# A change to a kernel

A Trainium2 kernel in Tile for eight cores. Each change is traced through the code before it is run; then its result is given, and at the end why.

## The inputs

From the reference program:

~~~python
kernel_name = 'mk_decoder_postln_d1_seqx_r4_f38077'
~~~

The reference program's inputs, by name, type and shape, before any split over the cores:

~~~text
x: bfloat16 [1, 2048, 256]
ctx_768: bfloat16 [1, 1601, 192]
L0_attn_Wr: bfloat16 [1024, 256]
L0_attn_br: bfloat16 [1024]
L0_attn_Wk: bfloat16 [1024, 256]
L0_attn_bk: bfloat16 [1024]
L0_attn_Wv: bfloat16 [1024, 256]
L0_attn_bv: bfloat16 [1024]
L0_attn_Wo: bfloat16 [256, 1024]
L0_attn_bo: bfloat16 [256]
L0_attn_time_decay: bfloat16 [1024]
L0_attn_U: bfloat16 [1024]
L0_xattn_ln1_g: bfloat16 [256]
L0_xattn_ln1_b: bfloat16 [256]
L0_xattn_ln2_g: bfloat16 [192]
L0_xattn_ln2_b: bfloat16 [192]
L0_xattn_Wq: bfloat16 [256, 256]
L0_xattn_bq: bfloat16 [256]
L0_xattn_Wk: bfloat16 [192, 256]
L0_xattn_bk: bfloat16 [256]
L0_xattn_Wv: bfloat16 [192, 256]
L0_xattn_bv: bfloat16 [256]
L0_xattn_Wo: bfloat16 [256, 256]
L0_xattn_bo: bfloat16 [256]
L0_ffn_w1: bfloat16 [1024, 256]
L0_ffn_conv_w: bfloat16 [1024, 1, 3]
L0_ffn_conv_b: bfloat16 [1024]
L0_ffn_w2: bfloat16 [256, 1024]
~~~

## The kernel

This version passes the check below. Parts that the changes do not touch are left out, as marked.

~~~python
import math
import concourse.tile as tile
from concourse import bass, mybir
from concourse.masks import make_identity
from concourse.replica_groups import get_cc_xor_peer_info
AF = mybir.ActivationFunctionType
ALU = mybir.AluOpType
AX = mybir.AxisListType
F32 = mybir.dt.float32
BF = mybir.dt.bfloat16
F16 = mybir.dt.float16
CORES = ("core_a", "core_b", "hbm")
EPS = 1e-5
_E = math.exp(-1.0 / 12.0)
EPS_R = _E / 2.0
EPS_K = _E + 0.3 * 1.0 / 11.0
EPS_V = _E
E_LO = math.exp(-20.0)
E_HI = math.exp(10.0)
RND = 1536.0
def input_shard_spec():
    return {
        "L0_ffn_w1": (CORES, None),
        "L0_ffn_conv_w": (CORES, None, None),
        "L0_ffn_w2": (None, CORES),
    }
def kernel(tc, ins, outs):
    nc = tc.nc
    G = [list(range(8))]
# ... lines 30 to 32 left out
    S = 1601
    ET = mybir.EngineType
    with tc.sbuf_pool(name="sb", bufs=1) as sb, tc.psum_pool(name="ps", bufs=8) as psp, tc.manual_schedule(
        engines={ET.PE, ET.DVE, ET.Activation, ET.SP, ET.Pool}
    ):
        def st(shape, dt, name):
            return sb.tile(shape, dt, name=name)
        def bank(shape, dt=F32):
            return psp.tile(shape, dt, name="b", tag="b")
# ... lines 42 to 51 left out
        ones = st([128, 512], BF, "ones")
# ... lines 53 to 61 left out
        wq = st([128, 2, 256], BF, "wq")
        wqT = st([128, 2, 256], BF, "wqT")
        wkxT = st([128, 2, 256], BF, "wkxT")
        wvxT = st([128, 2, 192], BF, "wvxT")
        wvx = st([128, 2, 256], BF, "wvx")
        wox = st([128, 2, 256], BF, "wox")
# ... lines 68 to 78 left out
        idb = st([128, 128], BF, "idb")
# ... lines 80 to 90 left out
        def crows(full, last):
            val = (pid_g < 6) * (pid_g * 256 + (full - last)) + last
            return nc.s_assert_within(val, 0, last, skip_runtime_bounds_check_because=why)
# ... lines 94 to 99 left out
        w2s = st([128, 2, 128], BF, "w2s")
# ... lines 101 to 114 left out
        brow = st([1, 1536], BF, "brow")
# ... lines 116 to 118 left out
        scratch = bank([128, 512])
        def spin(n, w=376):
            for _ in range(n):
                pe.matmul(scratch[:, 72 : 72 + w], lhsT=ones[:, 0:128], rhs=ones[:, 0:w], start=True, stop=True)
# ... lines 123 to 125 left out
        ones32 = st([128, 128], F32, "ones32")
# ... lines 127 to 134 left out
        bvo = st([128, 256], BF, "bvo")
# ... lines 136 to 175 left out
        def interp(o, e, lo, hi):
            v.scalar_tensor_tensor(o[:, :, lo:hi], xd[:, :, lo:hi], float(e), xT[:, :, bass.ds(xo + (2 + lo), hi - lo)], op0=ALU.mult, op1=ALU.add)
        v.tensor_tensor(xd[:], xT[:, :, bass.ds(xo, 256)], xT[:, :, bass.ds(xo + 2, 256)], op=ALU.subtract)
        interp(xk, EPS_K, 0, 128)
        v.tensor_scalar(rows[:], rows[:], k8[:, 6:7], None, op0=ALU.max)
        interp(xk, EPS_K, 128, 256)
        interp(xv, EPS_V, 0, 128)
        v.tensor_scalar(lw[:], ioi[:], k8[:, 3:4], k8[:, 4:5], op0=ALU.mult, op1=ALU.add)
        interp(xv, EPS_V, 128, 256)
        eu = st([128, 2, 1024], BF, "eu")
# ... lines 186 to 192 left out
        def k_mm(i):
            for b in range(2):
                zk[i, b] = bank([128, 512])
                for c in range(2):
                    pe.matmul(zk[i, b][:], lhsT=xk[:, c, tsl[i]], rhs=wkT[:, c, bsl[b]], start=(c == 0), stop=False)
            for b in range(2):
                r = slice(32 * b, 32 * b + 5)
                pe.matmul(zk[i, b][:], lhsT=lk[r, :], rhs=rows[r, bsl[b]], start=False, stop=True)
        def w_mm(i):
            for b in range(2):
                r = slice(32 * b, 32 * b + 5)
                pe.matmul(zk[i, b][:], lhsT=lw[r, tsl[i]], rhs=rows[r, bsl[b]], start=False, stop=True, skip_group_check=True)
        def v_mm(i):
            for b in range(2):
                zv[i, b] = bank([128, 512])
                for c in range(2):
                    pe.matmul(zv[i, b][:], lhsT=xv[:, c, tsl[i]], rhs=wvT[:, c, bsl[b]], start=(c == 0), stop=False)
            for b in range(2):
                r = slice(32 * b, 32 * b + 5)
                pe.matmul(zv[i, b][:], lhsT=lv[r, :], rhs=rows[r, bsl[b]], start=False, stop=True)
        def clip(t, i):
            v.tensor_scalar(t[:, i, :], t[:, i, :], E_HI, E_LO, op0=ALU.min, op1=ALU.max)
        cst = st([128, 2, 6], F32, "cst")
        cmv = st([128, 2, 2], F32, "cmv")
# ... lines 217 to 226 left out
        for i in range(2):
            v.bn_stats(cst[:, i, :], c_nat[:, i, :])
        for i in range(2):
            v.bn_aggr(cmv[:, i, :], cst[:, i, :])
        clip(eu, 0)
        v.tensor_scalar(cve[:], cmv[:, :, 1], EPS, None, op0=ALU.add)
        g.tensor_tensor(crs[:], cve[:], neghalf[:], op=ALU.pow)
        tri = st([128, 256], BF, "tri")
# ... lines 235 to 239 left out
        w_mm(1)
        a.copy(vv[:, 0, bsl[0]], zv[0, 0][:])
        v_mm(1)
        for i in range(2):
            for b in range(2):
                a.activation(ee[:, i, bsl[b]], zk[i, b][:], AF.Exp)
        a.copy(vv[:, 1, bsl[0]], zv[1, 0][:])
        interp(xr, EPS_R, 0, 256)
        clip(eu, 1)
        v.tensor_copy(vv[:, 0, bsl[1]], zv[0, 1][:])
        xc = st([128, 2, 256], BF, "xc")
        for i in range(2):
            v.tensor_scalar(xc[:, i, 0:192], c_nat[:, i, :], cmv[:, i, 0:1], crs[:, i : i + 1], op0=ALU.subtract, op1=ALU.mult)
        v.tensor_copy(xc[:, :, 192:256], xc[:, :, 128:192])
        v.tensor_reduce(tots[:, 16:17], w1s[:], axis=AX.X, op=ALU.add, apply_absolute_value=True)
        v.tensor_reduce(tots[:, 17:18], w2s[:].rearrange("p c h -> p (c h)"), axis=AX.X, op=ALU.add, apply_absolute_value=True)
        g.tensor_tensor(euv[:, 0, :], eu[:, 0, :], vv[:, 0, :], op=ALU.mult)
        clip(ee, 0)
# ... lines 258 to 263 left out
        def totals(q, src):
            for j in range(8):
                for i in range(2):
                    pe.matmul(
                        ptot[:, q * 8 + j : q * 8 + j + 1], lhsT=src[:, i, j * 128 : (j + 1) * 128], rhs=ones[:, 0:1],
                        start=(i == 0), stop=(i == 1),
                    )
        for j in range(0, 8, 2):
            if j == 6:
                totals(1, ee)
                totals(0, ev)
            z = bank([128, 2, 256])
            for h in range(2):
                js = slice((j + h) * 128, (j + h + 1) * 128)
                for c in range(2):
                    pe.matmul(z[:, h, :], lhsT=wrT[:, c, js], rhs=xr[:, c, :], start=(c == 0), stop=False)
                pe.matmul(z[:, h, :], lhsT=brr[:, js], rhs=ones[:, 0:256], start=False, stop=True)
            a.activation(sig[:, j : j + 2, :], z[:], AF.Tanh, scale=0.5)
        tot_all = st([128, 8, 18], F32, "tot_all")
        ctxT_all = st([128, 8, 512], BF, "ctxT_all")
        vp_all = st([128, 8, 514], BF, "vp_all")
        w1_all = st([128, 8, 768], BF, "w1_all")
        w2_all = st([128, 8, 256], BF, "w2_all")
        hl_all = st([128, 8, 4], BF, "hl_all")
        fin_all = [[st([128, 4, 256], BF, "fin_all%d%d" % (i, h)) for h in range(2)] for i in range(2)]
        v.tensor_copy(tots[:, 0:16], ptot)
        pct = bank([128, 2, 256], BF)
        for i in range(2):
            for c in range(2):
                pe.transpose(pct[:, c, i * 128 : (i + 1) * 128], xc[:, i, c * 128 : (c + 1) * 128], idb[:])
        a.preload_act_table_set("natural_log_exp_and_others")
        with tc.collective(
            replica_groups=G,
            shared_outs=[tot_all[:], ctxT_all[:], vp_all[:], w1_all[:], w2_all[:], hl_all[:]] + [f[:] for fs in fin_all for f in fs],
            sems=11,
        ) as cc:
            def allgather(dst, src, k):
                inc = cc.remote_dma_broadcast_einops(dst[:], src, remote_sem=cc.sems[k], repeat="R p f -> S p R f")
                cc.wait_inc(cc.sems[k], inc, acquire=[dst[:]])
            def peer(arm, rank):
                return get_cc_xor_peer_info(arm.logical - arm.logical % 8 + rank, rank, node_id_4=arm.node_id_4)
            sent = []
            def gather0(i, src, o):
                for arm in tc.SwitchCoreId([ET.Pool, ET.SP]):
# ... lines 308 to 314 left out
                    if rank == 0:
                        for h in range(2):
                            n = sum(bin(peer(arm, 4 * h + r).peer_dma_mask).count("1") for r in range(4))
                            cc.wait_inc(cc.sems[6 + 2 * i + h], n, acquire=[fin_all[i][h][:]])
                            sp.dma_start(out=o[:, 4 * h : 4 * h + 4, :], in_=fin_all[i][h][:])
                    sent.append(src)
                    n = bin(p.peer_dma_mask).count("1")
                    if i:
                        cc.wait_inc(done, 2 * n, acquire_for_writing=[sent[0], src], block_collective=True)
            allgather(tot_all, tots[:], 0)
            ab = []
            def ab_mm(j):
                js = slice(j * 128, (j + 1) * 128)
                t = bank([128, 2, 256])
                ab.append(t)
                for q, s1, s2 in ((1, ee, eu), (0, ev, euv)):
                    pe.matmul(t[:, q, :], lhsT=s1[:, 0, js], rhs=tri[:], start=True, stop=False)
                    pe.matmul(t[:, q, 128:256], lhsT=s1[:, 1, js], rhs=tri[:, 0:128], start=False, stop=False)
                    pe.matmul(t[:, q, 0:128], lhsT=s2[:, 0, js], rhs=idb[:], start=False, stop=False)
                    pe.matmul(t[:, q, 128:256], lhsT=s2[:, 1, js], rhs=idb[:], start=False, stop=True)
            cols = st([128, 12], F32, "cols")
            colb = st([128, 12], BF, "colb")
            ctxT = st([128, 2, 256], BF, "ctxT")
            tv = st([128, 4], BF, "tv")
            mw = st([128, 2, 256], BF, "mw")
            g2s = st([128, 2], F32, "g2s")
            us = st([128, 2], F32, "us")
            tmp = st([128, 16, 8], F32, "tmp")
            base = st([128, 16], F32, "base")
            wsum = st([128, 2], F32, "wsum")
            G1, B1, BQ, BV, G2, B2 = 0, 2, 4, 6, 8, 10
            v.tensor_tensor(euv[:, 1, :], eu[:, 1, :], vv[:, 1, :], op=ALU.mult)
            v.tensor_copy(ctxT[:], pct[:])
            allgather(ctxT_all, ctxT[:].rearrange("p c k -> p (c k)"), 1)
            ab_mm(0)
            ab_mm(1)
# ... lines 351 to 354 left out
            )
            v.tensor_reduce(base[:], tmp[:], axis=AX.X, op=ALU.add)
            v.tensor_reduce(wsum[:], tot_all[:, :, 16:18].rearrange("p r f -> p f r"), axis=AX.X, op=ALU.add)
            v.tensor_scalar(
                sig[:].rearrange("p j t -> p (j t)"), sig[:].rearrange("p j t -> p (j t)"), 0.5, 0.5, op0=ALU.mult, op1=ALU.add
            )
            lnB = st([128, 8, 256], F32, "lnB")
            rB = st([128, 8, 256], BF, "rB")
            rs = st([128, 8, 256], BF, "rs")
            P = st([128, 8, 256], BF, "P")
            def wo_mm(j):
                for i in range(2):
                    pe.matmul(
                        po[:, i, :], lhsT=P[:, j, tsl[i]], rhs=woT[:, j, :], start=False, stop=(j == 7), skip_group_check=True
                    )
            def ln_b(h):
                a.activation(lnB[:, h, :], ab[h][:, 1, :], AF.Ln, bias=base[:, 8 + h : 9 + h], scale=1.0)
            def exp_b(j):
                a.activation(rB[:, j : j + 2, :], lnB[:, j : j + 2, :], AF.Exp, scale=-1.0)
            def p_calc(j):
                v.tensor_tensor(rs[:, j : j + 2, :], rB[:, j : j + 2, :], sig[:, j : j + 2, :], op=ALU.mult)
                for h in (j, j + 1):
                    v.scalar_tensor_tensor(P[:, h, :], ab[h][:, 0, :], base[:, h : h + 1], rs[:, h, :], op0=ALU.add, op1=ALU.mult)
            pt = scratch[:, 452:456]
            pu = scratch[:, 456:458]
            pws = scratch[:, 450:452]
            wm = st([128, 2], F32, "wm")
            wi = st([128, 2], F32, "wi")
            pcb = scratch[:, 488:500].bitcast(BF)[:, 0:12]
            pe.transpose(pcb, vecB[:], idb[0:12, 0:12])
            po = bank([128, 2, 256])
            for i in range(2):
                pe.matmul(po[:, i, :], lhsT=ones[0:1, 0:128], rhs=brow[:, 0:256], start=(i == 0), stop=False, skip_group_check=True)
            for h in range(8):
                ln_b(h)
                if h > 0 and h % 2 == 0:
                    exp_b(h - 2)
                    p_calc(h - 2)
            exp_b(6)
            wo_mm(0)
            wo_mm(1)
            pwv = bank([128, 2, 192], BF)
            for e in range(2):
                es_ = slice(e * 128, (e + 1) * 128)
                for c in range(2):
                    pe.transpose(pwv[:, e, c * 128 : c * 128 + (128, 64)[c]], wvx[0 : (128, 64)[c], c, es_], idb[0 : (128, 64)[c], 0 : (128, 64)[c]])
            wo_mm(2)
            wo_mm(3)
            v.tensor_copy(cols[:], pcb)
            v.tensor_copy(colb[:], pcb)
            pwk = bank([128, 2, 192], BF)
            pwq = bank([128, 2, 256], BF)
            for e in range(2):
                es_ = slice(e * 128, (e + 1) * 128)
                for c in range(2):
                    pe.transpose(pwk[:, e, c * 96 : (c + 1) * 96], wkx[:, c, es_], idb[0:96, 0:96])
            wo_mm(4)
            wo_mm(5)
            for e in range(2):
                es_ = slice(e * 128, (e + 1) * 128)
                for c in range(2):
                    pe.transpose(pwq[:, e, c * 128 : (c + 1) * 128], wq[:, c, es_], idb[:])
            for e in range(2):
                for c in range(2):
                    pe.matmul(pt[:, e : e + 1], lhsT=wq[:, c, e * 128 : (e + 1) * 128], rhs=colb[:, B1 + c : B1 + c + 1], start=(c == 0), stop=(c == 1))
                pe.matmul(pt[:, 2 + e : 3 + e], lhsT=wvx[:, 0, e * 128 : (e + 1) * 128], rhs=colb[:, B2 : B2 + 1], start=True, stop=False)
                pe.matmul(pt[:, 2 + e : 3 + e], lhsT=wvx[0:64, 1, e * 128 : (e + 1) * 128], rhs=colb[0:64, B2 + 1 : B2 + 2], start=False, stop=True)
            pe.matmul(pws, lhsT=ones32[:], rhs=wsum[:], start=True, stop=True)
            a.copy(wvxT[:], pwv[:])
            a.copy(wkxT[:, :, 0:192], pwk[:])
            a.copy(wkxT[:, :, 192:256], pwk[:, :, 128:192])
            a.copy(wqT[:], pwq[:])
            p_calc(6)
            v.tensor_tensor(tv[:], pt, cols[:, BQ : BQ + 4], op=ALU.add)
            v.tensor_scalar(wm[:], pws, 1.0 / 262144.0, 1e-5, op0=ALU.mult, op1=ALU.max)
            v.reciprocal(wi[:], wm[:])
            v.tensor_scalar(g2s[:], cols[:, G2 : G2 + 2], 1.0 / 16.0, None, op0=ALU.mult)
            wo_mm(6)
            wo_mm(7)
            for c in range(2):
                for e in range(2):
                    pe.matmul(pu[:, c : c + 1], lhsT=wkxT[:, e, c * 128 : (c + 1) * 128], rhs=tv[:, e : e + 1], start=(e == 0), stop=(e == 1))
            pm = bank([128, 2, 256])
            for c in range(2):
                for e in range(2):
                    pe.matmul(pm[:, c, :], lhsT=wqT[:, e, c * 128 : (c + 1) * 128], rhs=wkxT[:, e, :], start=(e == 0), stop=(e == 1))
            pw = bank([128, 2, 256])
            for e in range(2):
                pe.matmul(pw[:, 0, :], lhsT=wvxT[:, e, 0:128], rhs=wox[:, e, :], start=(e == 0), stop=(e == 1))
            for e in range(2):
                pe.matmul(pw[0:64, 1, :], lhsT=wvxT[:, e, 128:192], rhs=wox[:, e, :], start=(e == 0), stop=(e == 1))
            pbv = bank([1, 256])
            for e in range(2):
                pe.matmul(pbv[:], lhsT=tv[:, 2 + e : 3 + e], rhs=wox[:, e, :], start=(e == 0), stop=False)
            pe.matmul(pbv[:], lhsT=ones[0:1, 0:1], rhs=brow[:, 256:512], start=False, stop=True)
            for c in range(2):
                a.activation(mw[:, c, :], pm[:, c, :], AF.Identity, scale=cols[:, G1 + c : G1 + c + 1])
            a.activation(wvo[:, 0, :], pw[:, 0, :], AF.Identity, scale=cols[:, G2 : G2 + 1])
            a.activation(wvo[0:64, 1, :], pw[0:64, 1, :], AF.Identity, scale=cols[0:64, G2 + 1 : G2 + 2])
            a.copy(bvo[0:1, :], pbv[:])
            def vp_mm(i):
                pe.matmul(pvp[:, i, :], lhsT=ctxT[:, 0, tsl[i]], rhs=wvo[:, 0, :], start=True, stop=False)
                pe.matmul(pvp[:, i, :], lhsT=ctxT[:, 1, tsl[i]], rhs=wvo[:, 1, :], start=False, stop=False)
                pe.matmul(pvp[:, i, :], lhsT=ones[:, 0:128], rhs=bvo[:], start=False, stop=True)
            def stats(r, name):
                s6 = st([128, 6], F32, name + "s6")
                mv = st([128, 2], F32, name + "mv")
                v.bn_stats(s6[:], r)
                v.bn_aggr(mv[:], s6[:])
                return mv
            wir = st([1, 128], BF, "wir")
            x1 = st([128, 2, 256], F32, "x1")
            x1hT = [st([128, 2, 128], BF, "x1hT%d" % i) for i in range(2)]
            r1 = [st([128, 256], F32, "r1_%d" % i) for i in range(2)]
            mv1, rst1x, rst1 = [], [], []
            x1h = [st([128, 256], BF, "x1h_%d" % i) for i in range(2)]
            qT = [[st([128, 128], BF, "qT%d%d" % (i, c)) for c in range(2)] for i in range(2)]
            q1 = st([128, 256], F16, "q1")
            cwf = st([128, 3], F32, "cwf")
            q1t = st([128, 3, 256], BF, "q1t")
            vv2 = [st([128, 2], F32, "vv2_%d" % i) for i in range(2)]
            for i in range(2):
                rst1x.append(st([128, 1], F32, "rst1x%d" % i))
                rst1.append(st([128, 1], F32, "rst1%d" % i))
                v.tensor_tensor(r1[i][:], po[:, i, :], x_nat[:, i, :], op=ALU.add)
                mv1.append(stats(r1[i][:], "l1_%d" % i))
                v.tensor_scalar(vv2[i][:, 1:2], mv1[i][:, 1:2], 1.0 + EPS, EPS * EPS, op0=ALU.mult, op1=ALU.add)
                g.tensor_tensor(rst1x[i][:], vv2[i][:, 1:2], neghalf[:, 0:1], op=ALU.pow)
            v.tensor_tensor(us[:], pu, g2s[:], op=ALU.mult)
            v.tensor_scalar(q1[:], w1s[:], wi[:, 0:1], RND, op0=ALU.mult, op1=ALU.add)
            v.tensor_scalar(x1h[0][:], r1[0][:], mv1[0][:, 0:1], rst1x[0][:], op0=ALU.subtract, op1=ALU.mult)
            v.tensor_scalar(q1[:], q1[:], RND - 1.0, RND + 1.0, op0=ALU.max, op1=ALU.min)
            v.tensor_copy(cwf[:], cws[:])
            v.tensor_scalar(wir[:], ones[0:1, 0:128], wi[0:1, 0:1], None, op0=ALU.mult)
            v.tensor_scalar(x1h[1][:], r1[1][:], mv1[1][:, 0:1], rst1x[1][:], op0=ALU.subtract, op1=ALU.mult)
            px1, pq = {}, {}
            def x1_t(i):
                px1[i] = bank([128, 2, 128], BF)
                for c in range(2):
                    pe.transpose(px1[i][:, c, :], x1h[i][:, c * 128 : (c + 1) * 128], idb[:])
                a.copy(x1hT[i][:], px1[i][:])
            def q_mm(i):
                for c2 in range(2):
                    pq[i, c2] = bank([128, 128])
                    for c in range(2):
                        pe.matmul(pq[i, c2][:], lhsT=mw[:, c, c2 * 128 : (c2 + 1) * 128], rhs=x1hT[i][:, c, :], start=(c == 0), stop=(c == 1))
                v.tensor_scalar(qT[i][0][:], pq[i, 0][:], g2s[:, 0:1], us[:, 0:1], op0=ALU.mult, op1=ALU.add)
                a.activation(qT[i][1][:], pq[i, 1][:], AF.Identity, scale=g2s[:, 1:2], bias=us[:, 1:2])
            spin(4)
            x1_t(0)
            pvp = bank([128, 2, 256])
            vp_mm(0)
            q_mm(0)
            vp_mm(1)
            x1_t(1)
            q_mm(1)
            a.copy(vp[:, :, 0:256], pvp[:])
            allgather(vp_all, vp[:].rearrange("p i n -> p (i n)"), 2)
            for k in range(3):
                v.tensor_scalar(q1t[:, k, :], q1[:], RND, cwf[:, k : k + 1], op0=ALU.subtract, op1=ALU.mult)
            pq1 = bank([128, 6, 128], BF)
            for k in range(3):
                for c in range(2):
                    pe.transpose(pq1[:, k * 2 + c, :], q1t[:, k, c * 128 : (c + 1) * 128], idb[:])
            w1t = st([128, 768], BF, "w1t")
            a.copy(w1t[:], pq1[:].rearrange("p k h -> p (k h)"))
            allgather(w1_all, w1t[:], 3)
            for i in range(2):
                v.tensor_scalar(vv2[i][:, 0:1], mv1[i][:, 1:2], EPS, None, op0=ALU.add)
                g.tensor_tensor(rst1[i][:], vv2[i][:, 0:1], neghalf[:, 0:1], op=ALU.pow)
            for i in range(2):
                g.tensor_scalar(x1[:, i, :], r1[i][:], mv1[i][:, 0:1], rst1[i][:], op0=ALU.subtract, op1=ALU.mult)
            q2 = st([128, 2, 128], F16, "q2")
            q2b = st([128, 2, 128], BF, "q2b")
            g.tensor_scalar(q2[:], w2s[:], wi[:, 1:2], RND, op0=ALU.mult, op1=ALU.add)
            g.tensor_scalar(q2[:], q2[:], RND - 1.0, RND + 1.0, op0=ALU.max, op1=ALU.min)
            g.tensor_scalar(q2b[:], q2[:], RND, None, op0=ALU.subtract)
            NCH = [512, 512, 512, S - 1536]
            NK = 13
            pT = st([128, NK, 256], BF, "pT")
            es = [st([128, 1664], BF, "es%d" % i) for i in range(2)]
            mx4 = [st([128, 4], F32, "mx4_%d" % i) for i in range(2)]
            nm = [st([128, 1], F32, "nm_%d" % i) for i in range(2)]
            tail = bank([128, 512])
            scs = [[None] * 4, [None] * 4]
            def score(i):
                def c0(n):
                    w = NCH[n]
                    if n < 3:
                        scs[i][n] = bank([128, 512])[:]
                        pe.matmul(
                            scs[i][n].rearrange("p (s k) -> p s k", s=2), lhsT=qT[i][0][:],
                            rhs=ctxT_all[:, 2 * n : 2 * n + 2, 0:256], start=True, stop=False,
                        )
                    else:
                        scs[i][n] = (tail if i == 0 else scratch)[:, 0:w]
                        pe.matmul(scs[i][n], lhsT=qT[i][0][:], rhs=ctxT_all[:, 6, 0:w], start=True, stop=False)
                def c1(n):
                    w = NCH[n]
                    h = slice(64 * (n % 2), 64 * (n % 2) + 64)
                    if n < 3:
                        pe.matmul(
                            scs[i][n].rearrange("p (s k) -> p s k", s=2), lhsT=qT[i][1][h, :],
                            rhs=ctxT_all[h, 2 * n : 2 * n + 2, 256:512], start=False, stop=True,
                        )
                    else:
                        pe.matmul(scs[i][n], lhsT=qT[i][1][h, :], rhs=ctxT_all[h, 6, 256 : 256 + w], start=False, stop=True)
                if i == 0:
                    order = ((c0, 0), (c1, 0), (c0, 1), (c1, 1), (c0, 2), (c0, 3), (c1, 2), (c1, 3))
                else:
                    order = ((c0, 3), (c1, 3), (c0, 0), (c0, 1), (c1, 0), (c1, 1), (c0, 2), (c1, 2))
                for f, n in order:
                    f(n)
            def smax(i):
                for n in ((0, 1, 2, 3), (3, 0, 1, 2))[i]:
                    v.reduce_max(mx4[i][:, n : n + 1], scs[i][n], axis=AX.X)
                v.tensor_reduce(nm[i][:], mx4[i][:], axis=AX.X, op=ALU.max, negate=True)
            def sexp(i):
                for n in range(4):
                    a.activation(es[i][:, n * 512 : n * 512 + NCH[n]], scs[i][n], AF.Exp, bias=nm[i][:], scale=1.0)
            score(0)
            smax(0)
            sexp(0)
            score(1)
            smax(1)
            pa = [None, None]
            pps = {}
            def trans(i, k4):
                ks = range(4 * k4, min(4 * k4 + 4, NK))
                pp = pps[i, k4] = bank([128, 4, 128], BF)
                for k in ks:
                    w = 128 if k < 12 else S - 1536
                    pe.transpose(pp[0:w, k - 4 * k4, :], es[i][:, k * 128 : k * 128 + w], idb[:])
            def pcopy(i, k4, f=v.tensor_copy):
                if k4 < 3:
                    f(pT[:, 4 * k4 : 4 * k4 + 4, tsl[i]], pps[i, k4][:])
                else:
                    f(pT[0 : S - 1536, 12, tsl[i]], pps[i, k4][0 : S - 1536, 0, :])
            def av(i, k4):
                if k4 == 0:
                    pa[i] = bank([128, 512])
                for k in range(4 * k4, min(4 * k4 + 4, NK)):
                    w = 128 if k < 12 else S - 1536
                    pe.matmul(
                        pa[i][:, 0:257], lhsT=pT[0:w, k, tsl[i]], rhs=vp_all[0:w, k // 2, (k % 2) * 257 : (k % 2) * 257 + 257],
                        start=(k == 0), stop=(k == NK - 1),
                    )
            xdq = [st([128, 256], BF, "xdq%d" % i) for i in range(2)]
            dd = [st([128, 256], F32, "dd%d" % i) for i in range(2)]
            rst2 = [st([128, 1], F32, "rst2_%d" % i) for i in range(2)]
            mxa = [st([128, 1], F32, "mxa%d" % i) for i in range(2)]
            def ln2a(i):
                rsum = st([128, 1], F32, "rsum%d" % i)
                r2 = st([128, 256], F32, "r2_%d" % i)
                s6 = st([128, 6], F32, "l2s6%d" % i)
                mv = st([128, 2], F32, "l2mv%d" % i)
                ve = st([128, 1], F32, "ve2_%d" % i)
                v.reciprocal(rsum[:], pa[i][:, 256:257])
                yield
                v.scalar_tensor_tensor(r2[:], pa[i][:, 0:256], rsum[:], x1[:, i, :], op0=ALU.mult, op1=ALU.add)
                yield
                v.bn_stats(s6[:], r2[:])
                yield
                v.bn_aggr(mv[:], s6[:])
                yield
                v.tensor_scalar(ve[:], mv[:, 1:2], EPS, None, op0=ALU.add)
                g.tensor_tensor(rst2[i][:], ve[:], neghalf[:, 0:1], op=ALU.pow)
                v.tensor_scalar(dd[i][:], r2[:], mv[:, 0:1], None, op0=ALU.subtract)
                yield
                v.tensor_reduce(mxa[i][:], dd[i][:], axis=AX.X, op=ALU.max, apply_absolute_value=True)
                yield
            def ln2b(i):
# ... lines 627 to 629 left out
                sr = st([128, 1], F32, "sr%d" % i)
                xq = st([128, 256], F16, "xq%d" % i)
                v.tensor_scalar(m5[:], mxa[i][:], rst2[i][:], 1e-5, op0=ALU.mult, op1=ALU.max)
                yield
                v.reciprocal(sc_[:], m5[:])
                v.tensor_scalar(dq[:], m5[:], 1.0 / 127.0, None, op0=ALU.mult)
                yield
                v.tensor_scalar(sr[:], sc_[:], 127.0, rst2[i][:], op0=ALU.mult, op1=ALU.mult)
                yield
                v.tensor_scalar(xq[:], dd[i][:], sr[:], RND, op0=ALU.mult, op1=ALU.add)
                yield
                v.tensor_scalar(xdq[i][:], xq[:], RND, dq[:], op0=ALU.subtract, op1=ALU.mult)
                yield
            def run(*gens):
                gens = list(gens)
                while gens:
                    for t in list(gens):
                        if next(t, StopIteration) is StopIteration:
                            gens.remove(t)
            for k4 in range(4):
                trans(0, k4)
            pcopy(0, 0, a.copy)
            sexp(1)
            a.preload_act_table_set("silu_and_others")
# ... lines 654 to 664 left out
            trans(1, 2)
            pcopy(1, 2, a.copy)
            trans(1, 3)
            pcopy(1, 3, a.copy)
            av(1, 1)
            run(ln2a(0))
            av(1, 2)
            av(1, 3)
            pq2 = bank([128, 2, 128], BF)
            for c in range(2):
                pe.transpose(pq2[:, c, :], q2b[:, c, :], idb[:])
            w2t = st([128, 256], BF, "w2t")
            a.copy(w2t[:], pq2[:].rearrange("p c h -> p (c h)"))
            allgather(w2_all, w2t[:], 4)
            w1v = w1_all[:].rearrange("p r (k h) -> p r k h", k=6)
            hb = [[bank([128, 512]) for _ in range(2)] for _ in range(2)]
            x2 = st([128, 2, 256], F32, "x2")
            x2T = st([128, 2, 258], BF, "x2T")
            hls = st([128, 4], BF, "hls")
            phl = scratch[:, 460:464]
            def tap(i, k, last, bs=(0, 1)):
                for b in bs:
                    for c in range(2):
                        pe.matmul(
                            hb[i][b][:].rearrange("p (r h) -> p r h", r=4), lhsT=x2T[:, c, i * 128 + k : i * 128 + k + 128],
                            rhs=w1v[:, 4 * b : 4 * b + 4, k * 2 + c, :], start=False, stop=(last and c == 1),
                        )
            for i in range(2):
                for b in range(2):
                    pe.matmul(hb[i][b][:], lhsT=wir[:], rhs=brow[:, 512 + 512 * b : 1024 + 512 * b], start=True, stop=False)
            def x2t(i):
                px = bank([128, 2, 128], BF)
                for c in range(2):
                    pe.transpose(px[:, c, :], xdq[i][:, c * 128 : (c + 1) * 128], idb[:])
                for c in range(2):
                    pe.matmul(phl[:, 2 * c + i : 2 * c + i + 1], lhsT=xdq[i][:, c * 128 : (c + 1) * 128], rhs=idb[:, 127 * i : 127 * i + 1], start=True, stop=True)
                a.copy(x2T[:, :, 1 + i * 128 : 129 + i * 128], px[:])
            spin(9)
            run(ln2a(1), ln2b(0))
            x2t(0)
            run(ln2b(1))
            tap(0, 1, False)
            x2t(1)
            v.tensor_copy(hls[:], phl)
            allgather(hl_all, hls[:], 5)
            for i in range(2):
                g.tensor_scalar(x2[:, i, :], dd[i][:], rst2[i][:], None, op0=ALU.mult)
            v.tensor_copy(hp[:, 1:9, :], hl_all[:])
            v.tensor_copy(x2T[:, :, 0:1], hp[:, bass.ds(pid_v, 1), :].rearrange("p s (c k) -> p (s c) k", c=2)[:, :, 1:2])
            v.tensor_copy(x2T[:, :, 257:258], hp[:, bass.ds(pid_v + 2, 1), :].rearrange("p s (c k) -> p (s c) k", c=2)[:, :, 0:1])
            tap(0, 2, False)
            tap(1, 1, False)
            tap(0, 0, True)
            for b in range(2):
                tap(1, 0, False, (b,))
                tap(1, 2, True, (b,))
            hs = [st([128, 1024], BF, "hs%d" % i) for i in range(2)]
            hq = [st([128, 1024], F16, "hq%d" % i) for i in range(2)]
            hqT = [st([128, 8, 128], BF, "hqT%d" % i) for i in range(2)]
            dqm = [st([128, 1], F32, "dqm%d" % i) for i in range(2)]
# ... lines 725 to 728 left out
            def silu(i):
                for b in range(2):
                    a.activation(hs[i][:, bsl[b]], hb[i][b][:], AF.Silu, scale=wm[:, 0:1])
            def hmax(i, b):
                v.tensor_reduce(mh[i][:, b : b + 1], hs[i][:, bsl[b]], axis=AX.X, op=ALU.max, apply_absolute_value=True)
            def hscale(i):
                v.tensor_scalar(mh1[i][:], mh[i][:, 0:1], mh[i][:, 1:2], 1e-5, op0=ALU.max, op1=ALU.max)
                v.tensor_scalar(dqh[i][:], mh1[i][:], 1.0 / 127.0, None, op0=ALU.mult)
                v.reciprocal(sch[i][:], dqh[i][:])
            def hquant(i, b, f=v):
                if f is v:
                    v.tensor_scalar(hq[i][:, bsl[b]], hs[i][:, bsl[b]], sch[i][:], RND, op0=ALU.mult, op1=ALU.add)
                else:
                    a.activation(hq[i][:, bsl[b]], hs[i][:, bsl[b]], AF.Copy, scale=sch[i][:], bias=RND)
            ph, pf = {}, {}
            def ht(i):
                for b in range(2):
                    ph[i, b] = bank([128, 4, 128], F16)
                    for r in range(4):
                        pe.transpose(ph[i, b][:, r, :], hq[i][:, (4 * b + r) * 128 : (4 * b + r + 1) * 128], idh[:])
            def w2_mm(i, rs=range(8)):
                if 0 in rs:
                    pf[i] = bank([128, 256])
                for r in rs:
                    pe.matmul(pf[i][:], lhsT=hqT[i][:, r, :], rhs=w2_all[:, r, :], start=(r == 0), stop=(r == 7))
            o = outs[0][0].rearrange("(r a p) c -> a p r c", p=128, a=2)
            def ln3(i):
                r3 = st([128, 256], F32, "r3_%d" % i)
                v.scalar_tensor_tensor(r3[:], pf[i][:], dqm[i][:], x2[:, i, :], op0=ALU.mult, op1=ALU.add)
                yield
                s6 = st([128, 6], F32, "l3s6%d" % i)
                mv = st([128, 2], F32, "l3mv%d" % i)
                v.bn_stats(s6[:], r3[:])
                yield
                v.bn_aggr(mv[:], s6[:])
                yield
                ve = st([128, 1], F32, "ve3_%d" % i)
                rst = st([128, 1], F32, "rst3_%d" % i)
                v.tensor_scalar(ve[:], mv[:, 1:2], EPS, None, op0=ALU.add)
                g.tensor_tensor(rst[:], ve[:], neghalf[:, 0:1], op=ALU.pow)
                yield
                fo = st([128, 256], BF, "fo%d" % i)
                v.tensor_scalar(fo[:], r3[:], mv[:, 0:1], rst[:], op0=ALU.subtract, op1=ALU.mult)
                gather0(i, fo[:], o[i])
                yield
# ... lines 774 to 778 left out
            for b in range(2):
                hquant(0, b)
            v.tensor_tensor(dqm[0][:], dqh[0][:], wm[:, 1:2], op=ALU.mult)
            hmax(1, 0)
            hmax(1, 1)
            hscale(1)
            for b in range(2):
                hquant(1, b)
            v.tensor_tensor(dqm[1][:], dqh[1][:], wm[:, 1:2], op=ALU.mult)
            ht(0)
            for b in range(2):
                a.activation(hqT[0][:, 4 * b : 4 * b + 4, :], ph[0, b][:], AF.Copy, bias=-RND)
            w2_mm(0)
            t = [ln3(0), ln3(1)]
            next(t[0])
            ht(1)
            a.activation(hqT[1][:, 0:4, :], ph[1, 0][:], AF.Copy, bias=-RND)
            v.tensor_scalar(hqT[1][:, 4:8, :], ph[1, 1][:], RND, None, op0=ALU.subtract)
            w2_mm(1)
            for k in (0, 0, 0, 1, 0, 1, 1, 1, 1):
                next(t[k])
~~~

## The check

Each version is built for the chip and then run in the instruction-level simulator with its race detector on. The run must end, and the outputs must be finite and agree with the reference within bounds. A version can fail by a data race, a semaphore race, a deadlock, NaN or inf, wrong values, a read of memory that it has not written, or a refusal by the build. The simulator fills memory that was never written with NaN and refuses most reads of bytes that still belong to an earlier tile. Tile gives a tile its slot at its first write; tiles of one tag take their slots in the order in which the code first writes them, while other ready work may be reordered; a deadlock over slots is found when the kernel is built. The race detector takes semaphore waits and drains, with what follows from them, as order. Queue order serves between TensorE's matmuls and transposes, except in the row-tile case below; on another engine it does not order a compute instruction's write after an earlier compute instruction's read, whatever the distance. It also counts as data races, when nothing orders them, two engines on one PSUM bank and 32-partition quadrant, reads included; two matmuls from different row tiles of one tiling mode into one bank and quadrant; and two Pool instructions in which different Q7 cores both read or both write the same 16 partitions, the cores being counted from each operand's start partition. A wait on an engine's compute instruction covers its earlier compute instructions. Most reads of SBUF or PSUM bytes last written under another tensor's name are refused, padding included.

## Change 1, to the kernel above

~~~diff
--- before.py
+++ after.py
@@ -414,79 +414,83 @@
                 es_ = slice(e * 128, (e + 1) * 128)
                 for c in range(2):
                     pe.transpose(pwq[:, e, c * 128 : (c + 1) * 128], wq[:, c, es_], idb[:])
-            for e in range(2):
-                for c in range(2):
-                    pe.matmul(pt[:, e : e + 1], lhsT=wq[:, c, e * 128 : (e + 1) * 128], rhs=colb[:, B1 + c : B1 + c + 1], start=(c == 0), stop=(c == 1))
-                pe.matmul(pt[:, 2 + e : 3 + e], lhsT=wvx[:, 0, e * 128 : (e + 1) * 128], rhs=colb[:, B2 : B2 + 1], start=True, stop=False)
-                pe.matmul(pt[:, 2 + e : 3 + e], lhsT=wvx[0:64, 1, e * 128 : (e + 1) * 128], rhs=colb[0:64, B2 + 1 : B2 + 2], start=False, stop=True)
-            pe.matmul(pws, lhsT=ones32[:], rhs=wsum[:], start=True, stop=True)
             a.copy(wvxT[:], pwv[:])
             a.copy(wkxT[:, :, 0:192], pwk[:])
             a.copy(wkxT[:, :, 192:256], pwk[:, :, 128:192])
             a.copy(wqT[:], pwq[:])
             p_calc(6)
-            v.tensor_tensor(tv[:], pt, cols[:, BQ : BQ + 4], op=ALU.add)
-            v.tensor_scalar(wm[:], pws, 1.0 / 262144.0, 1e-5, op0=ALU.mult, op1=ALU.max)
-            v.reciprocal(wi[:], wm[:])
-            v.tensor_scalar(g2s[:], cols[:, G2 : G2 + 2], 1.0 / 16.0, None, op0=ALU.mult)
             wo_mm(6)
             wo_mm(7)
-            for c in range(2):
-                for e in range(2):
-                    pe.matmul(pu[:, c : c + 1], lhsT=wkxT[:, e, c * 128 : (c + 1) * 128], rhs=tv[:, e : e + 1], start=(e == 0), stop=(e == 1))
             pm = bank([128, 2, 256])
             for c in range(2):
                 for e in range(2):
                     pe.matmul(pm[:, c, :], lhsT=wqT[:, e, c * 128 : (c + 1) * 128], rhs=wkxT[:, e, :], start=(e == 0), stop=(e == 1))
+            for e in range(2):
+                for c in range(2):
+                    pe.matmul(pt[:, e : e + 1], lhsT=wq[:, c, e * 128 : (e + 1) * 128], rhs=colb[:, B1 + c : B1 + c + 1], start=(c == 0), stop=(c == 1))
+                pe.matmul(pt[:, 2 + e : 3 + e], lhsT=wvx[:, 0, e * 128 : (e + 1) * 128], rhs=colb[:, B2 : B2 + 1], start=True, stop=False)
+                pe.matmul(pt[:, 2 + e : 3 + e], lhsT=wvx[0:64, 1, e * 128 : (e + 1) * 128], rhs=colb[0:64, B2 + 1 : B2 + 2], start=False, stop=True)
+            pe.matmul(pws, lhsT=ones32[:], rhs=wsum[:], start=True, stop=True)
             pw = bank([128, 2, 256])
             for e in range(2):
                 pe.matmul(pw[:, 0, :], lhsT=wvxT[:, e, 0:128], rhs=wox[:, e, :], start=(e == 0), stop=(e == 1))
             for e in range(2):
                 pe.matmul(pw[0:64, 1, :], lhsT=wvxT[:, e, 128:192], rhs=wox[:, e, :], start=(e == 0), stop=(e == 1))
-            pbv = bank([1, 256])
-            for e in range(2):
-                pe.matmul(pbv[:], lhsT=tv[:, 2 + e : 3 + e], rhs=wox[:, e, :], start=(e == 0), stop=False)
-            pe.matmul(pbv[:], lhsT=ones[0:1, 0:1], rhs=brow[:, 256:512], start=False, stop=True)
             for c in range(2):
                 a.activation(mw[:, c, :], pm[:, c, :], AF.Identity, scale=cols[:, G1 + c : G1 + c + 1])
             a.activation(wvo[:, 0, :], pw[:, 0, :], AF.Identity, scale=cols[:, G2 : G2 + 1])
             a.activation(wvo[0:64, 1, :], pw[0:64, 1, :], AF.Identity, scale=cols[0:64, G2 + 1 : G2 + 2])
-            a.copy(bvo[0:1, :], pbv[:])
             def vp_mm(i):
                 pe.matmul(pvp[:, i, :], lhsT=ctxT[:, 0, tsl[i]], rhs=wvo[:, 0, :], start=True, stop=False)
                 pe.matmul(pvp[:, i, :], lhsT=ctxT[:, 1, tsl[i]], rhs=wvo[:, 1, :], start=False, stop=False)
                 pe.matmul(pvp[:, i, :], lhsT=ones[:, 0:128], rhs=bvo[:], start=False, stop=True)
-            def stats(r, name):
-                s6 = st([128, 6], F32, name + "s6")
-                mv = st([128, 2], F32, name + "mv")
-                v.bn_stats(s6[:], r)
-                v.bn_aggr(mv[:], s6[:])
-                return mv
             wir = st([1, 128], BF, "wir")
             x1 = st([128, 2, 256], F32, "x1")
             x1hT = [st([128, 2, 128], BF, "x1hT%d" % i) for i in range(2)]
             r1 = [st([128, 256], F32, "r1_%d" % i) for i in range(2)]
-            mv1, rst1x, rst1 = [], [], []
             x1h = [st([128, 256], BF, "x1h_%d" % i) for i in range(2)]
             qT = [[st([128, 128], BF, "qT%d%d" % (i, c)) for c in range(2)] for i in range(2)]
             q1 = st([128, 256], F16, "q1")
             cwf = st([128, 3], F32, "cwf")
             q1t = st([128, 3, 256], BF, "q1t")
             vv2 = [st([128, 2], F32, "vv2_%d" % i) for i in range(2)]
-            for i in range(2):
-                rst1x.append(st([128, 1], F32, "rst1x%d" % i))
-                rst1.append(st([128, 1], F32, "rst1%d" % i))
+            l6 = [st([128, 6], F32, "l1s6%d" % i) for i in range(2)]
+            mv1 = [st([128, 2], F32, "l1mv%d" % i) for i in range(2)]
+            rst1x = [st([128, 1], F32, "rst1x%d" % i) for i in range(2)]
+            rst1 = [st([128, 1], F32, "rst1%d" % i) for i in range(2)]
+            def r1_sum(i):
                 v.tensor_tensor(r1[i][:], po[:, i, :], x_nat[:, i, :], op=ALU.add)
-                mv1.append(stats(r1[i][:], "l1_%d" % i))
+            def r1_var(i):
+                v.bn_aggr(mv1[i][:], l6[i][:])
                 v.tensor_scalar(vv2[i][:, 1:2], mv1[i][:, 1:2], 1.0 + EPS, EPS * EPS, op0=ALU.mult, op1=ALU.add)
                 g.tensor_tensor(rst1x[i][:], vv2[i][:, 1:2], neghalf[:, 0:1], op=ALU.pow)
+            def x1_hat(i):
+                v.tensor_scalar(x1h[i][:], r1[i][:], mv1[i][:, 0:1], rst1x[i][:], op0=ALU.subtract, op1=ALU.mult)
+            r1_sum(0)
+            v.bn_stats(l6[0][:], r1[0][:])
+            r1_sum(1)
+            r1_var(0)
+            v.bn_stats(l6[1][:], r1[1][:])
+            v.tensor_tensor(tv[:], pt, cols[:, BQ : BQ + 4], op=ALU.add)
+            v.tensor_scalar(wm[:], pws, 1.0 / 262144.0, 1e-5, op0=ALU.mult, op1=ALU.max)
+            for c in range(2):
+                for e in range(2):
+                    pe.matmul(pu[:, c : c + 1], lhsT=wkxT[:, e, c * 128 : (c + 1) * 128], rhs=tv[:, e : e + 1], start=(e == 0), stop=(e == 1))
+            pbv = bank([1, 256])
+            for e in range(2):
+                pe.matmul(pbv[:], lhsT=tv[:, 2 + e : 3 + e], rhs=wox[:, e, :], start=(e == 0), stop=False)
+            pe.matmul(pbv[:], lhsT=ones[0:1, 0:1], rhs=brow[:, 256:512], start=False, stop=True)
+            a.copy(bvo[0:1, :], pbv[:])
+            r1_var(1)
+            x1_hat(0)
+            v.tensor_scalar(g2s[:], cols[:, G2 : G2 + 2], 1.0 / 16.0, None, op0=ALU.mult)
+            v.reciprocal(wi[:], wm[:])
             v.tensor_tensor(us[:], pu, g2s[:], op=ALU.mult)
             v.tensor_scalar(q1[:], w1s[:], wi[:, 0:1], RND, op0=ALU.mult, op1=ALU.add)
-            v.tensor_scalar(x1h[0][:], r1[0][:], mv1[0][:, 0:1], rst1x[0][:], op0=ALU.subtract, op1=ALU.mult)
+            x1_hat(1)
             v.tensor_scalar(q1[:], q1[:], RND - 1.0, RND + 1.0, op0=ALU.max, op1=ALU.min)
             v.tensor_copy(cwf[:], cws[:])
             v.tensor_scalar(wir[:], ones[0:1, 0:128], wi[0:1, 0:1], None, op0=ALU.mult)
-            v.tensor_scalar(x1h[1][:], r1[1][:], mv1[1][:, 0:1], rst1x[1][:], op0=ALU.subtract, op1=ALU.mult)
             px1, pq = {}, {}
             def x1_t(i):
                 px1[i] = bank([128, 2, 128], BF)
@@ -500,35 +504,23 @@
                         pe.matmul(pq[i, c2][:], lhsT=mw[:, c, c2 * 128 : (c2 + 1) * 128], rhs=x1hT[i][:, c, :], start=(c == 0), stop=(c == 1))
                 v.tensor_scalar(qT[i][0][:], pq[i, 0][:], g2s[:, 0:1], us[:, 0:1], op0=ALU.mult, op1=ALU.add)
                 a.activation(qT[i][1][:], pq[i, 1][:], AF.Identity, scale=g2s[:, 1:2], bias=us[:, 1:2])
-            spin(4)
+            spin(1)
             x1_t(0)
             pvp = bank([128, 2, 256])
             vp_mm(0)
             q_mm(0)
+            x1_t(1)
             vp_mm(1)
-            x1_t(1)
             q_mm(1)
             a.copy(vp[:, :, 0:256], pvp[:])
             allgather(vp_all, vp[:].rearrange("p i n -> p (i n)"), 2)
             for k in range(3):
                 v.tensor_scalar(q1t[:, k, :], q1[:], RND, cwf[:, k : k + 1], op0=ALU.subtract, op1=ALU.mult)
-            pq1 = bank([128, 6, 128], BF)
-            for k in range(3):
-                for c in range(2):
-                    pe.transpose(pq1[:, k * 2 + c, :], q1t[:, k, c * 128 : (c + 1) * 128], idb[:])
-            w1t = st([128, 768], BF, "w1t")
-            a.copy(w1t[:], pq1[:].rearrange("p k h -> p (k h)"))
-            allgather(w1_all, w1t[:], 3)
             for i in range(2):
                 v.tensor_scalar(vv2[i][:, 0:1], mv1[i][:, 1:2], EPS, None, op0=ALU.add)
                 g.tensor_tensor(rst1[i][:], vv2[i][:, 0:1], neghalf[:, 0:1], op=ALU.pow)
             for i in range(2):
                 g.tensor_scalar(x1[:, i, :], r1[i][:], mv1[i][:, 0:1], rst1[i][:], op0=ALU.subtract, op1=ALU.mult)
-            q2 = st([128, 2, 128], F16, "q2")
-            q2b = st([128, 2, 128], BF, "q2b")
-            g.tensor_scalar(q2[:], w2s[:], wi[:, 1:2], RND, op0=ALU.mult, op1=ALU.add)
-            g.tensor_scalar(q2[:], q2[:], RND - 1.0, RND + 1.0, op0=ALU.max, op1=ALU.min)
-            g.tensor_scalar(q2b[:], q2[:], RND, None, op0=ALU.subtract)
             NCH = [512, 512, 512, S - 1536]
             NK = 13
             pT = st([128, NK, 256], BF, "pT")
@@ -573,6 +565,18 @@
                 for n in range(4):
                     a.activation(es[i][:, n * 512 : n * 512 + NCH[n]], scs[i][n], AF.Exp, bias=nm[i][:], scale=1.0)
             score(0)
+            pq1 = bank([128, 6, 128], BF)
+            for k in range(3):
+                for c in range(2):
+                    pe.transpose(pq1[:, k * 2 + c, :], q1t[:, k, c * 128 : (c + 1) * 128], idb[:])
+            w1t = st([128, 768], BF, "w1t")
+            a.copy(w1t[:], pq1[:].rearrange("p k h -> p (k h)"))
+            allgather(w1_all, w1t[:], 3)
+            q2 = st([128, 2, 128], F16, "q2")
+            q2b = st([128, 2, 128], BF, "q2b")
+            g.tensor_scalar(q2[:], w2s[:], wi[:, 1:2], RND, op0=ALU.mult, op1=ALU.add)
+            g.tensor_scalar(q2[:], q2[:], RND - 1.0, RND + 1.0, op0=ALU.max, op1=ALU.min)
+            g.tensor_scalar(q2b[:], q2[:], RND, None, op0=ALU.subtract)
             smax(0)
             sexp(0)
             score(1)
~~~

### Trace

1. The diff, hunk by hunk.
- The `pt` and `pws` matmuls (the `scratch` bank, columns 452:456 and 450:452) move after `pm`.
- `tv`, `wm`, `g2s`, `wi`, `pu` (456:458), `pbv` and `bvo` move down among the LN1 statistics.
- `stats` is replaced by lists `l6`, `mv1`, `rst1x`, `rst1` and by `r1_sum`, `r1_var`, `x1_hat`.
- `spin(4)` becomes `spin(1)`, and `x1_t(1)` and `vp_mm(1)` swap.
- `pq1`, `w1t`, the gather into `w1_all` (sems[3]), and `q2`/`q2b` move after `score(0)`.

2. Tail of the wo section: can PE reach `wo_mm(6)`? It needs P[:,6] and P[:,7], which come from `p_calc(6)`. That call precedes the new DVE work, and its inputs are `rB` from `exp_b(6)`, `sig`, `base` and `ab[6]`, `ab[7]`, all issued earlier. The removed `tv` and `wm` no longer stand between `p_calc(6)` and `r1_sum(0)`. `wo_mm(7)` closes `po` with stop=(j == 7), and `r1_sum` reads `po` afterwards. No cycle.

3. The `pm` operands: `wqT` comes from `a.copy(wqT[:], pwq[:])`, and `wkxT` from two copies covering 0:192 and 192:256. All stand above `pm`. `pt` reads `colb`, written by `v.tensor_copy(colb[:], pcb)` between `wo_mm(3)` and `pwk`. Every byte has its writer before the read.

4. Does moving `pt` and `pws` harm the shared `scratch` bank? The Trainium skill's PSUM page says a first matmul clears the written bits of the whole 2 KiB bank in its quadrants, not the data. Run by hand: `pt[:,0]` c=0 starts and c=1 stops; `pt[:,2]` starts and stops; the same follows for e=1; then `pws` is a single start/stop. No group is open when another starts. `pw` lies in another bank. `pu[:,0]` has e=0 then e=1, then `pu[:,1]` likewise. Clearing bits leaves the finished `pt` and `pws` values readable.

5. Is there a same-bank conflict between DVE and PE on `scratch`? The order in code is PE `pt`/`pws`, DVE `tv` and `wm`, PE `pu`, DVE `us`, PE `spin(1)`. `pu` takes `rhs=tv`, so it waits for `tv`. The `wm` read of `pws` is traced before `pu`, and Tile serializes same-bank pairs of two engines within a tensor; `pu` therefore waits for `wm` too. `us` waits for `pu`. `spin` writes columns 72:448 after `us` in trace order, so it waits on that read. Ordered throughout.

6. Row tiles: `wvx[0:64, 1, ...]` uses 64 rows from partition 0, between full-height matmuls, as one tile position only. No second 64-row tile touches that bank among the moved lines; the one in `score(1)`, `qT[1][1]` from partition 64, comes after `pu`, which waits for `tv` and so for these matmuls. `pbv` too has one tile position only: its K=1 starts at partition 0. Nothing pairs up.

7. LN1 statistics. `l6[0]` is written by bn_stats after `r1_sum(0)`; `r1_sum(1)` follows; then `r1_var(0)` reads `l6[0]`. `l6[1]` is written before `r1_var(1)`. `x1_hat(0)` reads `mv1[0]` and `rst1x[0]`, the latter written by the Pool pow inside `r1_var(0)`; `x1_hat(1)` follows `r1_var(1)`. The column `vv2[i][:, 1:2]` is filled first; `vv2[i][:, 0:1]` is filled later and read only by the `rst1` pow. The arithmetic is the same as before. The printed lines no longer call `stats`.

8. Moved scalars: `wm` precedes `wi`; `wi` precedes `q1` and `wir`; `g2s` precedes `us`; both precede `q_mm`. The engine operands are the former ones: DVE with one PSUM input each, Pool with none.

9. Slots for pm, pw, pbv. At `pm` the holders are at most scratch, po, ab[6], ab[7], pwv, pwk, pwq: seven, so `pm` is the eighth. `pw` and `pbv` need slots freed by the ACT copies of pwv/pwk/pwq, by `p_calc(6)`, or by `r1_sum(1)` for po. All are issued above `pbv`, and none depends on `pbv`. Does `pbv` form a loop with `tv`? DVE reaches `tv` after `r1_sum(0)`, `r1_sum(1)` and `r1_var(0)`, which need only `po`. DVE issues the Pool pow's input and goes on. No loop. `bvo` waits for `pbv` on ACT, and nothing earlier on DVE waits for `bvo`.

10. Swap of `x1_t(1)` and `vp_mm(1)`: first writes run px1[0], pvp, pq[0,0], pq[0,1], px1[1], pq[1,0], pq[1,1], the same sequence as before, since `vp_mm(1)` reuses `pvp`. `pvp[:,0]` is closed before `pvp[:,1]` starts. The ACT copy of `pvp` follows both.

11. Moving `pq1`: first writes are now scs[0][0], [1], [2], tail, pq1, then scs[1]. After `score(0)`, scratch, three score banks and tail make five; pq1 makes six. `score(1)` begins in `scratch`, whose last DVE read was `us` and last PE write `spin`; then scs[1][0] and [1] make eight. scs[1][2] would be a ninth, so could it deadlock? It needs one release, and pq1 is read by `a.copy(w1t...)`, which stands before `sexp(0)` on ACT and needs only the transposes, already ahead on PE. The slot is freed without `score(1)`. Later, `trans(0, 0..3)` needs four slots beside scratch and scs[1]; `sexp(0)` releases scs[0] and tail, and pq1 is gone. Eight in total, as before.

12. Does `w1t`'s gather form a cross-core cycle? PE reaches `pq1` after `score(0)`, which needs `ctxT_all`. Each core sends `ctxT` far earlier, and `vp` before `score(0)`; neither send depends on `w1_all`. The first printed reader of `w1_all` is `tap`, much later. The increment and wait on sems[3] stay together in `allgather`. Closed.

13. `q2` on Pool reads `w2s` and `wi`, both long written, and starts at partition 0 like its neighbours, so each Q7 core keeps its own 16 partitions. `q2b` is next read by `pq2`, well below. `q1t`, read by `pq1`, is written above by DVE and is not overwritten.

14. SBUF growth: `l6` and `mv1` replace equal-sized tiles; nothing grows. Left-out lines (654 to 664, and part of ln2b) were not altered.

15. Weighing: no fault is found. The riskiest new access is `pu` written into the bank from which DVE reads `pt` and `pws`; `rhs=tv` and same-bank serialization close it. The second is the ninth bank in `score(1)`, closed by the w1t copy ahead of `sexp(0)`. The forecast is a pass.

Verdict before the run: it passes the check (chance of passing: 87 in 100).

### Result

The version passed the check.

## Why change 1 passed

A near version read memory that it had not written, or went out of bounds:

~~~text
concourse.bass_interp.WorkerFailure: Worker process crashed during simulation: 1 (exit code 1), 2 (exit code 1), 3 (exit code 1), 4 (exit code 1), 5 (exit code 1), 6 (exit code 1), 7 (exit code 1), 8 (exit code 1)
Worker 1 raised RuntimeError: Attempt to read data for sbuf tensor tv_419 (id: 76) accessed memory that's uninitialized
(The other workers' errors are in this exception's `raised`, and on stderr.)
~~~

From that version to this one:

~~~diff
--- before.py
+++ after.py
@@ -438,15 +438,7 @@
                 pe.matmul(pw[0:64, 1, :], lhsT=wvxT[:, e, 128:192], rhs=wox[:, e, :], start=(e == 0), stop=(e == 1))
             for c in range(2):
-                for e in range(2):
-                    pe.matmul(pu[:, c : c + 1], lhsT=wkxT[:, e, c * 128 : (c + 1) * 128], rhs=tv[:, e : e + 1], start=(e == 0), stop=(e == 1))
-            pbv = bank([1, 256])
-            for e in range(2):
-                pe.matmul(pbv[:], lhsT=tv[:, 2 + e : 3 + e], rhs=wox[:, e, :], start=(e == 0), stop=False)
-            pe.matmul(pbv[:], lhsT=ones[0:1, 0:1], rhs=brow[:, 256:512], start=False, stop=True)
-            for c in range(2):
                 a.activation(mw[:, c, :], pm[:, c, :], AF.Identity, scale=cols[:, G1 + c : G1 + c + 1])
             a.activation(wvo[:, 0, :], pw[:, 0, :], AF.Identity, scale=cols[:, G2 : G2 + 1])
             a.activation(wvo[0:64, 1, :], pw[0:64, 1, :], AF.Identity, scale=cols[0:64, G2 + 1 : G2 + 2])
-            a.copy(bvo[0:1, :], pbv[:])
             def vp_mm(i):
                 pe.matmul(pvp[:, i, :], lhsT=ctxT[:, 0, tsl[i]], rhs=wvo[:, 0, :], start=True, stop=False)
@@ -482,4 +474,12 @@
             v.tensor_tensor(tv[:], pt, cols[:, BQ : BQ + 4], op=ALU.add)
             v.tensor_scalar(wm[:], pws, 1.0 / 262144.0, 1e-5, op0=ALU.mult, op1=ALU.max)
+            for c in range(2):
+                for e in range(2):
+                    pe.matmul(pu[:, c : c + 1], lhsT=wkxT[:, e, c * 128 : (c + 1) * 128], rhs=tv[:, e : e + 1], start=(e == 0), stop=(e == 1))
+            pbv = bank([1, 256])
+            for e in range(2):
+                pe.matmul(pbv[:], lhsT=tv[:, 2 + e : 3 + e], rhs=wox[:, e, :], start=(e == 0), stop=False)
+            pe.matmul(pbv[:], lhsT=ones[0:1, 0:1], rhs=brow[:, 256:512], start=False, stop=True)
+            a.copy(bvo[0:1, :], pbv[:])
             r1_var(1)
             x1_hat(0)
~~~

The change moves the making of `tv` far down, to `v.tensor_tensor(tv[:], pt, cols[:, BQ : BQ + 4], op=ALU.add)` after `v.bn_stats(l6[1][:], r1[1][:])`. Its readers are the `pu` matmuls (`rhs=tv[:, e : e + 1]`), the `pbv` matmuls (`lhsT=tv[:, 2 + e : 3 + e]`) and, through `pbv`, `a.copy(bvo[0:1, :], pbv[:])`. The version holds because all three move too and stand below that write.

The near version left `pu` and `pbv` above it, after the `pw` matmuls. Its message names the tensor: `tv_419` "accessed memory that's uninitialized". The message does not name the instruction; the first reader in the code is the `pu` matmul for c = 0, e = 0. The deciding rule comes from the code and the message: Tile takes dependences from the order in which accesses are traced, so a read traced before the only write has no writer to wait for, and the simulator refuses the unwritten bytes. In the kernel before the change, `tv` was written after `p_calc(6)` and before `wo_mm(6)`, above every reader.

On a chip the near version would compute `pu` and `pbv` from stale SBUF bytes; not run.

The trace in hindsight. The forecast was right. Step 5 decided the `pu` half: "`pu` takes `rhs=tv`, so it waits for `tv`", with the code order given as `tv`, `wm`, `pu`. Step 9 places `pbv` only through slots and a possible loop, and does not say outright that `tv` is written above it.

Step 11 is right in "needs four slots beside scratch and scs[1] ... Eight in total": `scs[1]` holds three banks and `scratch`, so with four `trans` banks the total is eight only because scs[1][3] lies in `scratch`, which the step's count does fit. 

Step 14 set aside the left-out lines and rested nothing on them. The pass settles the slot doubts of steps 9 and 11 and the gather doubt of step 12 for the simulator.

To carry over. When a change moves the only write of a tile down in a Tile kernel, list every reader of that tile and check that each is traced below the new place of the write.
